# A change to a kernel

A Trainium2 kernel in raw Bass for eight cores. Each change is traced through the code before it is run; then its result is given, and at the end why.

## The inputs

From the reference program:

~~~python
kernel_name = 'mk_xattn_ffn_d2_seqx_r4_8a31a8'
~~~

The reference program's inputs, by name, type and shape, before any split over the cores:

~~~text
x: float32 [16, 256, 256]
ctx_768: float32 [16, 256, 192]
mask_BxS_bk0: bool [16, 256]
L0_xattn_q_w: float32 [256, 256]
L0_xattn_q_b: float32 [256]
L0_xattn_kv_w: float32 [192, 512]
L0_xattn_kv_b: float32 [512]
L0_xattn_proj_w: float32 [256, 256]
L0_xattn_proj_b: float32 [256]
L0_ffn_w_gate: float32 [704, 256]
L0_ffn_w_up: float32 [704, 256]
L0_ffn_w_down: float32 [256, 704]
L1_xattn_Wq: float32 [256, 256]
L1_xattn_Wkv: float32 [512, 192]
L1_ffn_ternary_weight: int32 [256, 256]
L1_ffn_bias: float32 [256]
L1_ffn_act_scale: float32 []
~~~

## The kernel

This version passes the check below. Parts that the changes do not touch are left out, as marked.

~~~python
from contextlib import ExitStack
import concourse.bass as bass
from concourse import mybir
F32 = mybir.dt.float32
F16 = mybir.dt.float16
I32 = mybir.dt.int32
U8 = mybir.dt.uint8
ALU = mybir.AluOpType
ACT = mybir.ActivationFunctionType
AX_X = mybir.AxisListType.X
CORES = 8
P = 128
BATCH, N, C = 16, 256, 256
B = BATCH // CORES
CC = 192
H, D = 16, 16
I = 704
BLK = 16
T = N // P
KC = C // P
CK = CC // 2
IC = 6
# ... lines 23 to 30 stand in the diff
EPS = 1e-5
# ... lines 32 to 40 stand in the diff
    rep = lambda a: a.unsqueeze(2).to_broadcast([P, n, BLK])
    need(step(vec.tensor_reduce(amax, wide(src), AX_X, ALU.max, apply_absolute_value=True)))
    need(step(vec.tensor_scalar(scale, amax, 1.0 / 6.0, 1e-12, ALU.mult, ALU.max)))
    s_inv = step(vec.reciprocal(inv, scale))
    s_scaled = step(vec.tensor_scalar(scaled, scale, gain, None, ALU.mult))
    need(s_inv)
    s_xn = step(vec.tensor_tensor(wide(f0), wide(src), rep(inv), ALU.mult))
    need(s_scaled)
# ... lines 49 to 55 left out
    need(s_sh)
    step(vec.tensor_tensor(sl16, scaled, sh, ALU.subtract))
    s_sh16 = step(vec.tensor_copy(sh16, sh))
    need(s_t)
    s_sum = step(vec.scalar_tensor_tensor(f0, f0, 1.0 - 2.0 ** -22, f1, ALU.mult, ALU.add))
    need(s_sum)
    s_grid = step(vec.tensor_tensor(r16, f0, f1, ALU.subtract))
    need(s_grid)
# ... lines 64 to 71 stand in the diff
        sems = {}
        def sem(name):
            if name not in sems:
                sems[name] = ctx.enter_context(nc.semaphore(name))
            return sems[name]
        def sb(name, shape, dt=F32):
            return ctx.enter_context(nc.sbuf_tensor(name, shape, dt))
        def per_batch(name, shape, dt=F32):
            return [sb(f"{name}{b}", shape, dt) for b in batches]
        banks = ctx.enter_context(nc.psum_tensor("banks", [P, 8, 512], F32))
        bank = lambda n: banks[:, n, :]
# ... lines 83 to 87 left out
        w_kv0 = sb("w_kv0", [P, 2, 2 * C])
# ... lines 89 to 96 left out
        qb = sb("qb", [P, 2])
# ... lines 98 to 113 left out
        ctxT = per_batch("ctxT", [CK + 1, 2, N])
        m_in = per_batch("m_in", [P, T], U8)
        m_f = per_batch("m_f", [P, T])
        y = per_batch("y", [P, T, C])
        stats = {s: per_batch(f"stats_{s}", [P, T, 6]) for s in "PFQL"}
        mean_var = {s: per_batch(f"mean_var_{s}", [P, T, 2]) for s in "PFQL"}
        var_eps = {s: per_batch(f"var_eps_{s}", [P, T]) for s in "PFQL"}
        rstd = {s: per_batch(f"rstd_{s}", [P, T]) for s in "PFQL"}
# ... lines 122 to 134 stand in the diff
        x3b = per_batch("x3b", [P, T, C])
        f_grid = sb("f_grid", [P, T * C], F16)
        f_lo = per_batch("f_scale_lo", [P, 96], F16)
        f_q = per_batch("f_q", [P, 2, T, C], F16)
        f_qT = per_batch("f_qT", [P, 2, KC, N], F16)
# ... lines 140 to 144 left out
        l_x = [f_q[b][:, 0, :, :] for b in batches]
        l_xT = [f_qT[b][:, 0, :, :] for b in batches]
        fills = []
# ... lines 148 to 154 stand in the diff
                pe.wait_ge(sem(f"bank_read{at(name) % SHARED}"), at(name) // SHARED)
        def filled(ins, name):
            ins.then_inc(sem(f"bank_filled{at(name) % SHARED}"), 1)
        def wait_filled(eng, name):
            eng.wait_ge(sem(f"bank_filled{at(name) % SHARED}"), at(name) // SHARED + 1)
        def read(ins, name):
            ins.then_inc(sem(f"bank_read{at(name) % SHARED}"), 1)
        def wait_read(eng, name):
            eng.wait_ge(sem(f"bank_read{at(name) % SHARED}"), at(name) // SHARED + 1)
        rounds = [(l, b) for l in (0, 1) for b in batches]
        round_of = lambda l, b: rounds.index((l, b))
        halves_of = lambda name, rows=P: bank_of(name)[0:rows, :].rearrange("p (c n) -> p c n", c=2)
        block = ctx.enter_context(nc.Block())
        @block.tensor
        def _(pe):
            def transpose32(name, src):
                take_bank(pe, name)
                for c in range(KC):
                    for t in range(T):
                        last = nc.tensor.transpose(bank_of(name)[:, c * N + t * P:c * N + (t + 1) * P],
                                                   src[:, t, c * P:(c + 1) * P], ident[:, :])
                filled(last, name)
            def transpose16(name, srcs, rows=P):
                take_bank(pe, name)
                t16 = bank_of(name).bitcast(F16)
                for n, s in enumerate(srcs):
                    last = nc.tensor.transpose(t16[0:rows, n * P:(n + 1) * P], s, ident16[:, :])
                filled(last, name)
            def features(name, w, xT, rows):
                take_bank(pe, name)
                for m in range(2):
                    for c in range(2):
                        last = nc.tensor.matmul(bank_of(name)[:, m * N:(m + 1) * N],
# ... lines 188 to 190 left out
            def tokens(name, xT, w, rows, col):
                take_bank(pe, name)
                for t in range(T):
                    for c in range(2):
                        last = nc.tensor.matmul(bank_of(name)[:, t * C:(t + 1) * C],
                                                xT[0:rows[c], c, t * P:(t + 1) * P], w[0:rows[c], c, col:col + C],
                                                start=(c == 0), stop=(c == 1))
                filled(last, name)
            def product(dst, a, b, chunks):
                terms = [(p_a, p_b, c) for c in chunks for p_a, p_b in ((0, 0), (1, 0), (0, 1))]
                for n, (p_a, p_b, c) in enumerate(terms):
                    last = nc.tensor.matmul(dst, a(p_a, c), b(p_b, c), start=(n == 0), stop=(n == len(terms) - 1))
                return last
            def weight_t(n, p, k):
                pe.wait_ge(sem(("w_hi_ready", "w_lo_ready")[p]), n + 1)
                at_ = lambda c: (c * KC + k) * P if n < 2 else (k * IC + c) * P
                transpose16(f"W{n}{p}{k}", [w_parts[n % 2][:, p, at_(c):at_(c) + P] for c in range(IC)])
            def weight(n):
# ... lines 209 to 262 stand in the diff
                for t in range(T):
                    name = f"O{l}{b}{t}"
                    take_bank(pe, name)
                    for g in range(4):
                        last = nc.tensor.transpose(bank_of(name)[:, g * P:(g + 1) * P],
                                                   oT[:, g, t * P:(t + 1) * P], ident[:, :])
                    filled(last, name)
# ... lines 270 to 295 left out
            def down(t, b):
                name = f"DN{t}{b}"
                for p in range(2):
                    wait_read(pe, f"H{t}{p}{b}")
# ... lines 300 to 313 left out
            def linear(b):
# ... lines 315 to 317 left out
                take_bank(pe, name)
                for t in range(T):
                    for c in range(KC):
                        last = nc.tensor.matmul(bank_of(name)[:, t * C:(t + 1) * C],
# ... lines 322 to 333 stand in the diff
            for b in batches:
                pe.wait_ge(sem(f"loaded_ctx{b}"), 16)
                features(f"k0{b}", w_kv0, ctxT[b], (CK + 1, CK))
                pe.wait_ge(sem("loaded_q0"), 16)
                pe.wait_ge(sem(f"P_y{b}"), T)
# ... lines 339 to 372 stand in the diff
            gate_or_up("U", 0, 0, 0)
            o_rows(0, 1)
            weight_t(2, 1, 0)
            gate_or_up("G", 0, 1, 0)
            weight_t(2, 1, 1)
            gate_or_up("U", 0, 1, 0)
            project(1)
            tokens("v11", ctxT[1], w_kv1, (CK, CK), C)
# ... lines 381 to 391 left out
            query1_features(0)
            down(0, 1)
# ... lines 394 to 422 stand in the diff
        @block.sync
# ... lines 424 to 447 stand in the diff
                             ).then_inc(sem("out_stored"), 16)
            whole = I // P * P
            for b in batches:
                load(f"ctx{b}", ctxT[b][0:CK, :, :], ctx_t[b].rearrange("(c k) n -> k c n", k=CK))
                if b == 0:
                    load("kv0", w_kv0[0:CK, :, :], kv_w.rearrange("(c p) n -> p c n", p=CK))
                    load("kv0", w_kv0[CK:CK + 1, 0, :], kv_b.unsqueeze(0))
                load(f"x{b}", xr[b][:, :, :], x[b].rearrange("(t p) c -> p t c", p=P))
            load("q0", w_q0[:, :, :], q_w.rearrange("(c p) n -> p c n", p=P))
            with nc.allow_non_contiguous_dma(reason="256 biases, once"):
                load("qb", qb[:, :], q_b.rearrange("(c p) -> p c", p=P))
            sp.wait_ge(sem("pad_zeroed"), 2)
            load("gate", nat["gate"][:, 0:IC - 1, :], w_gate[0:whole, :].rearrange("(c p) n -> p c n", p=P))
# ... lines 461 to 486 stand in the diff
        @block.scalar
        def _(act):
            def load(name, dst, src):
                act.dma_start(dst, src).then_inc(sem(f"loaded_{name}"), 16)
            def copy(name, dst, src):
                wait_filled(act, name)
                read(nc.scalar.activation(dst, src, ACT.Copy), name)
            def parts_hi(w, l, b):
                name = f"{w}{l}{b}"
# ... lines 496 to 510 stand in the diff
                wait_filled(act, name)
                nc.scalar.activation(v_aug[l][b][:, :, :, 0:D],
                                     bank_of(name).rearrange("p (t h d) -> p t h d", t=T, h=H), ACT.Copy
                                     ).then_inc(sem(f"v_ready{l}{b}"), 1)
                act.wait_ge(sem(f"v_ready{l}{b}"), 1)
                act.sem_inc(sem(f"bank_read{at(name) % SHARED}"), 1)
            def weight_part(n, p, k):
                name = f"W{n}{p}{k}"
                t16 = bank_of(name).bitcast(F16)
                if n < 2:
                    copy(name, w_gu[:, p, k, n * I:(n + 1) * I], t16[:, 0:I])
                else:
                    copy(name, w_dn[:, p, :, k * P:(k + 1) * P],
                         t16[:, 0:IP].rearrange("p (c m) -> p c m", c=IC))
            def weight(n):
# ... lines 526 to 540 stand in the diff
                    wait_filled(act, "O{}{}{}".format(*rounds[r - 1], T - 1))
                act.wait_ge(sem("pv_done"), 4 * r + 2 * half + 2)
                nc.scalar.activation(oT[:, 2 * half:2 * half + 2, :],
                                     bank(O_BANK).rearrange("p (g n) -> p g n", g=2), ACT.Copy
                                     ).then_inc(sem("o_bank_read"), 1)
            def copy_max(l, b, f):
                copy(f"M{l}{b}{f}", m_T[l][b][:, f, :], bank_of(f"M{l}{b}{f}").bitcast(F16)[0:H, 0:N])
# ... lines 548 to 562 left out
            def quantized(b):
                copy(f"FT{b}", f_qT[b][:, :, :, :].rearrange("p a c n -> p (a c n)"), bank_of(f"FT{b}").bitcast(F16))
            def bring_table(func):
                nc.scalar.activation(rstd["P"][0][:, :], rstd["P"][1][:, :], func)
            def integers(b):
                copy(f"XI{b}", l_xT[b][:, :, :].rearrange("p c n -> p (c n)"),
                     bank_of(f"XI{b}").bitcast(F16)[:, 0:KC * N])
            for b in batches:
# ... lines 571 to 578 stand in the diff
            load("q1", w_q1[:, :, :], wq1_t.rearrange("(c p) n -> p c n", p=P))
            load("t", nat_t[:, :, :], wt_t.rearrange("(c p) n -> p c n", p=P))
            load("b1", b1[:, :], bias1.partition_broadcast(P))
            load("asc", asc[:, :], act_scale.partition_broadcast(P))
            with nc.allow_non_contiguous_dma(reason="256 bytes a sequence"):
                for b in batches:
# ... lines 585 to 612 stand in the diff
                weight_part(2, c, 1)
            transposed("OX1", 1)
            values_in(1, 1)
# ... lines 616 to 629 left out
            hidden(1, 1)
# ... lines 631 to 654 stand in the diff
            def inverse_deviation(s, b):
                pool.wait_ge(sem(f"{s}_ve{b}"), 1)
                nc.gpsimd.tensor_tensor(rstd[s][b][:, :], var_eps[s][b][:, :], minus_half[:, :], ALU.pow
                                        ).then_inc(sem(f"{s}_rstd{b}"), 1)
            def lo_product(lo, grid, scale, n):
                wide = lambda a: a.rearrange("p (b k) -> p b k", k=BLK)
                return nc.gpsimd.tensor_tensor(wide(lo), wide(grid),
                                               scale[:, 0:n].unsqueeze(2).to_broadcast([P, n, BLK]), ALU.mult)
            def weight(n, name, meanwhile=lambda: None):
                b3 = lambda a: a.rearrange("p (b k) -> p b k", k=BLK)
                src = nat[name][:, :, :].rearrange("p c n -> p (c n)")
                pool.wait_ge(sem("w_inv_ready"), n + 1)
                nc.gpsimd.tensor_tensor(b3(wf0[:, :]), b3(src), w_inv[n][:, :].unsqueeze(2).to_broadcast(
                    [P, IC * C // BLK, BLK]), ALU.mult).then_inc(sem("w_xn_ready"), 1)
                if n == 0:
                    pool.wait_ge(sem("w_xn_ready"), 1)
                    nc.gpsimd.memset(nat["down"][:, :, I:IP], 0.0).then_inc(sem("down_padded"), 1)
                meanwhile()
                pool.wait_ge(sem("w_step_ready"), n + 1)
                nc.gpsimd.tensor_tensor(wf0[:, :], wf0[:, :], wf1[:, :], ALU.add).then_inc(sem("w_rounded"), 1)
                pool.wait_ge(sem("w_rounded"), n + 1)
                nc.gpsimd.tensor_tensor(w_grid[n % 2][:, :], wf0[:, :], wf1[:, :], ALU.subtract
                                        ).then_inc(sem("w_grid_ready"), 1)
# ... lines 678 to 692 left out
            def biased(b):
                pool.wait_ge(sem("loaded_pb"), 16)
                pool.wait_ge(sem(f"P_y{b}"), T)
                for t in range(T):
                    ins = nc.gpsimd.tensor_tensor(xr[b][:, t, :], xr[b][:, t, :], pb[:, :], ALU.add)
                ins.then_inc(sem(f"xb_ready{b}"), 1)
            def add_bias(b):
                pool.wait_ge(sem("loaded_b1"), 16)
                pool.wait_ge(sem(f"x3_ready{b}"), T)
                for t in range(T):
                    ins = nc.gpsimd.tensor_tensor(x3b[b][:, t, :], xr[b][:, t, :], b1[:, :], ALU.add)
                ins.then_inc(sem(f"x3b_ready{b}"), 1)
# ... lines 705 to 711 left out
                                        ).then_inc(sem("ident_ready"), 1)
# ... lines 713 to 722 stand in the diff
            pool.wait_ge(sem("v_aug_zeroed"), 2 * B)
            for l in (0, 1):
                for b in batches:
                    nc.gpsimd.memset(v_aug[l][b][:, :, :, D:D + 1], 1.0).then_inc(sem("v_aug_ones"), 1)
            weight(0, "gate")
            weight_products(0)
            weight(1, "up", lambda: [biased(b) for b in batches])
# ... lines 730 to 748 left out
        def _(dve):
            chain = [0]
            def step(ins):
                chain[0] += 1
                ins.then_inc(sem("dve_chain"), 1)
                return chain[0]
            def need(n):
                dve.wait_ge(sem("dve_chain"), n)
            def normalize(s, src, b, factor=None, meanwhile=lambda: None):
# ... lines 758 to 760 left out
                for t in range(T):
                    need(aggr[t])
                    last = step(nc.vector.bn_aggr(mean_var[s][b][:, t, :], stats[s][b][:, t, :]))
# ... lines 764 to 769 left out
                if factor is not None:
                    last = step(nc.vector.tensor_tensor(rstd_f[s][b][:, :], r[:, :], factor, ALU.mult))
                    r = rstd_f[s][b]
                    need(last)
                for t in range(T):
                    nc.vector.tensor_scalar(y[b][:, t, :], src[:, t, :], mean_var[s][b][:, t, 0:1],
                                            r[:, t:t + 1], ALU.subtract, ALU.mult).then_inc(sem(f"{s}_y{b}"), 1)
            def parts_lo(w, l, b):
                name = f"{w}{l}{b}"
                dve.wait_ge(sem(f"{w}{l}_hi{b}"), 1)
                hi, lo = parts[w][b][:, 0, :, :], parts[w][b][:, 1, :, :]
                if name[0:2] == "q0":
                    for m in range(2):
                        ins = nc.vector.scalar_tensor_tensor(lo[:, m, :], bank_of(name)[:, m * N:(m + 1) * N],
                                                             qb[:, m:m + 1], hi[:, m, :], ALU.add, ALU.subtract)
                else:
                    ins = nc.vector.tensor_tensor(lo, halves_of(name), hi, ALU.subtract)
                read(ins, name)
            def weight_scale(n, name):
                dve.wait_ge(sem(f"loaded_{name}"), 16 if n == 2 else 32)
                amax, scale, t1, sh, scaled = [c[:, :] for c in w_small]
                src = nat[name][:, :, :].rearrange("p c n -> p (c n)").rearrange("p (b k) -> p b k", k=BLK)
# ... lines 792 to 800 left out
                need(step(vec.scalar_tensor_tensor(t1, scaled, 2.0 ** 15 + 1, scaled, ALU.mult, ALU.subtract)))
                need(step(vec.scalar_tensor_tensor(sh, scaled, 2.0 ** 15 + 1, t1, ALU.mult, ALU.subtract)))
                vec.tensor_tensor(w_lo[n][:, :], scaled, sh, ALU.subtract)
                vec.tensor_copy(w_hi[n][:, :], sh).then_inc(sem("w_scale_ready"), 1)
            def weight_step(n):
                dve.wait_ge(sem("w_xn_ready"), n + 1)
                need(step(nc.vector.tensor_scalar(wf1[:, :].bitcast(I32), wf0[:, :].bitcast(I32), 0x7F800000, None,
# ... lines 808 to 828 stand in the diff
                    wait_filled(dve, name)
                    o = bank_of(name).rearrange("p (h c) -> p h c", c=HB)
                    need(step(nc.vector.reciprocal(rsum[b][:, t, :], o[:, :, D])))
                    if l == 1:
                        wait_filled(dve, f"OX{b}")
                    nc.vector.tensor_tensor(o_n[b][:, t, :].rearrange("p (h d) -> p h d", h=H), o[:, :, 0:D],
                                            rsum[b][:, t, :].unsqueeze(2).to_broadcast([P, H, D]), ALU.mult
# ... lines 836 to 840 left out
                    dve.sem_inc(sem(f"bank_read{at(name) % SHARED}"), 1)
# ... lines 842 to 858 left out
            def hidden(t, c, b):
                wait_read(dve, f"G{t}{c}{b}")
# ... lines 861 to 866 left out
                dve.sem_inc(sem(f"bank_read{at(name) % SHARED}"), 1)
            def quantize_hidden(t, b):
                dve.wait_ge(sem(f"hid_ready{b}"), 2 * t + 2)
                if b > 0:
                    dve.wait_ge(sem(f"hq_lo{b - 1}"), t + 1)
                    for p in range(2):
                        wait_filled(dve, f"H{t}{p}{b - 1}")
# ... lines 874 to 896 left out
            def result(b):
                wait_filled(dve, f"LF{b}")
                dve.wait_ge(sem(f"x3b_ready{b}"), 1)
                nc.vector.scalar_tensor_tensor(
                    y[b][:, :, :].rearrange("p t c -> p (t c)"), bank_of(f"LF{b}"), asc[:, 0:1],
                    x3b[b][:, :, :].rearrange("p t c -> p (t c)"), ALU.mult, ALU.add).then_inc(sem(f"res_ready{b}"), 1)
                dve.wait_ge(sem(f"res_ready{b}"), 1)
# ... lines 904 to 910 stand in the diff
                if b == 0:
                    parts_lo("k", 0, b)
            parts_lo("q", 0, 0)
            weight_scale(0, "gate")
# ... lines 915 to 927 stand in the diff
            quantize_input(0)
# ... lines 929 to 931 left out
            need(step(nc.vector.tensor_scalar(asc[:, :], asc[:, :], 1e-5, None, ALU.max)))
            need(step(nc.vector.reciprocal(asc_inv[:, :], asc[:, :])))
# ... lines 934 to 953 left out
            parts_lo("k", 1, 1)
# ... lines 955 to 964 stand in the diff
            outputs(1, 1)
            integers(1)
            result(1)
_INS = ["x", "ctx_768", "mask_BxS_bk0", "L0_xattn_q_w", "L0_xattn_q_b", "L0_xattn_kv_w", "L0_xattn_kv_b",
        "L0_xattn_proj_w", "L0_xattn_proj_b", "L0_ffn_w_gate", "L0_ffn_w_up", "L0_ffn_w_down", "L1_xattn_Wq",
# ... lines 970 to 975 stand in the diff
    from concourse import mybir as _mybir
# ... lines 977 to 979 left out
    for name in _INS:
        a = _np.asarray(inputs[name])
        if name in _TRANSPOSED:
# ... lines 983 to 988 stand in the diff
                part = part.view(_np.int32)
            arrays[f"in_{name}"] = part
        args.append(nc.dram_tensor(f"in_{name}", part.shape, _mybir.dt.from_np(part.dtype),
                                   kind="ExternalInput").ap())
    args.append(nc.dram_tensor("out_0", (B, N, C), F32, kind="ExternalOutput").ap())
# ... lines 994 to 996 left out
~~~

## The check

Each version is built for the chip and then run in the instruction-level simulator with its race detector on. The run must end, and the outputs must be finite and agree with the reference within bounds. A version can fail by a data race, a semaphore race, a deadlock, NaN or inf, wrong values, a read of memory that it has not written, or a refusal by the build. The simulator fills memory that was never written with NaN and refuses most reads of bytes that still belong to an earlier tile. The race detector takes semaphore waits and drains, with what follows from them, as order. Queue order serves between TensorE's matmuls and transposes, except in the row-tile case below; on another engine it does not order a compute instruction's write after an earlier compute instruction's read, whatever the distance. It also counts as data races, when nothing orders them, two engines on one PSUM bank and 32-partition quadrant, reads included; two matmuls from different row tiles of one tiling mode into one bank and quadrant; and two Pool instructions in which different Q7 cores both read or both write the same 16 partitions, the cores being counted from each operand's start partition. A wait on an engine's compute instruction covers its earlier compute instructions. Most reads of SBUF or PSUM bytes last written under another tensor's name are refused, padding included.

## Change 1, to the kernel above

~~~diff
--- before.py
+++ after.py
@@ -23,8 +23,11 @@
 IP = IC * P
 GC = I // 2
 HB = 32
-SROW = 4 * D
-MROW = 96
+NP = H // 2
+HALF = NP // 2
+HROW = P // 2
+SROW = 3 * D
+MROW = SROW + 2
 MSC = 64.0
 MSC_PAIR = 2.0 ** 41 * (1 + 0x5400 / 2.0 ** 23)
 SCALE = float(D) ** -0.5
@@ -32,9 +35,9 @@
 WS = 64.0
 HS = 16.0
 MAGIC = 1.5 * 2.0 ** 23
-SHARED = 3
-FIRST_SHARED = 5
-O_BANK = 4
+SHARED = 7
+O_BANK = 7
+LAG = 7
 def fp4_quantize(vec, step, need, src, n, small, f0, f1, r16, hi, gain, product=None):
     amax, scale, inv, t1, sh, scaled, sh16, sl16 = [c[:, 0:n] for c in small]
     wide = lambda a: a.rearrange("p (b k) -> p b k", k=BLK)
@@ -64,8 +67,6 @@
     return vec.tensor_tensor(wide(hi), wide(r16), rep(sh16), ALU.mult)
 def two_layers(nc, x, ctx_t, mask, q_w, q_b, kv_w, kv_b, proj_w, proj_b, w_gate, w_up, w_down,
                wq1_t, wkv1_t, wt_t, bias1, act_scale, out):
-    parts_dram = {(w, l, b): nc.dram_tensor(f"{w}{l}{b}_parts", [2, H, D, N], F16, kind="Internal").ap()
-                  for w in "qk" for l in (0, 1) for b in range(B)}
     mask = mask.bitcast(U8)
     batches = range(B)
     with ExitStack() as ctx:
@@ -122,13 +123,12 @@
         rstd_f = {s: per_batch(f"rstd_f_{s}", [P, T]) for s in "QL"}
         yT = per_batch("yT", [P, KC, N])
         parts = {w: per_batch(f"{w}_parts", [P, 2, 2, N], F16) for w in "qk"}
-        stack = {w: per_batch(f"{w}_stack", [P, H, N], F16) for w in "qk"}
+        stack = {w: per_batch(f"{w}_stack", [P, NP, N], F16) for w in "qk"}
         v_aug = [per_batch(f"v_aug{l}", [P, T, H, HB]) for l in (0, 1)]
-        negmax = [per_batch(f"negmax{l}", [P, T, H]) for l in (0, 1)]
-        m_parts = [per_batch(f"m_parts{l}", [P, 2, T, 2, H // 2], F16) for l in (0, 1)]
+        negmax = [per_batch(f"negmax{l}", [P, T, 2, NP]) for l in (0, 1)]
+        m_parts = [per_batch(f"m_parts{l}", [P, 2, T, 2, 2, HALF], F16) for l in (0, 1)]
         m_T = [per_batch(f"m_T{l}", [H, 2, N], F16) for l in (0, 1)]
         probs = sb("probs", [P, 8, T * N])
-        max_rows = probs[0:2, 0:H * N // 2 // (T * N), :].rearrange("p s n -> p (s n)").bitcast(F16)
         oT = sb("oT", [P, 4, N])
         rsum = per_batch("rsum", [P, T, H])
         o_n = per_batch("o_n", [P, T, C])
@@ -148,7 +148,7 @@
         def at(name):
             return fills.index(name)
         def bank_of(name):
-            return bank(FIRST_SHARED + at(name) % SHARED)
+            return bank(at(name) % SHARED)
         def take_bank(pe, name):
             fills.append(name)
             if at(name) >= SHARED:
@@ -209,54 +209,64 @@
                 for p in range(2):
                     for k in range(2):
                         weight_t(n, p, k)
-            def scores(l, b, ns):
-                for n in ns:
-                    t, pair, g = n % T, n // T, round_of(l, b) * 16 + n
-                    if g >= 2:
-                        pe.wait_ge(sem("max_taken"), g - 1)
-                    for k in range(2):
-                        h = 2 * pair + k
-                        last = nc.tensor.matmul(bank(g % 2)[:, k * N:(k + 1) * N],
-                                                stack["q"][b][0:MROW, h, t * P:(t + 1) * P],
-                                                stack["k"][b][0:MROW, h, :], start=True, stop=True)
-                    last.then_inc(sem("scores_ready"), 1)
-            def scores_t(l, b, h):
-                g = round_of(l, b) * H + h
-                if g >= 2:
-                    pe.wait_ge(sem("probs_ready"), g - 1)
+            def scores(l, b, p):
+                names = [f"S{l}{b}{2 * p + j}" for j in range(2)]
+                for name in names:
+                    take_bank(pe, name)
+                for t in range(T):
+                    for j, name in enumerate(names):
+                        rows = slice(j * HROW, j * HROW + SROW)
+                        last = nc.tensor.matmul(bank_of(name)[:, t * N:(t + 1) * N],
+                                                stack["q"][b][rows, p, t * P:(t + 1) * P],
+                                                stack["k"][b][rows, p, :], start=True, stop=True)
+                        if t == T - 1:
+                            filled(last, name)
+            def scores_t(l, b, p):
+                if p % HALF == 0:
+                    pe.wait_ge(sem(f"m_stack{l}{b}{p // HALF}"), 32)
+                    pe.wait_ge(sem(f"ones_set{b}"), 1)
+                names = [f"T{l}{b}{2 * p + j}" for j in range(2)]
+                for name in names:
+                    take_bank(pe, name)
                 for c in range(T):
-                    last = nc.tensor.matmul(bank(2 + h % 2)[:, c * N:(c + 1) * N],
-                                            stack["k"][b][:, h, c * P:(c + 1) * P],
-                                            stack["q"][b][:, h, :], start=True, stop=True)
-                last.then_inc(sem("sT_filled"), 1)
-            def values(l, b, g, c):
+                    for j, name in enumerate(names):
+                        rows = slice(j * HROW, j * HROW + MROW)
+                        last = nc.tensor.matmul(bank_of(name)[:, c * N:(c + 1) * N],
+                                                stack["k"][b][rows, p, c * P:(c + 1) * P],
+                                                stack["q"][b][rows, p, :], start=True, stop=True)
+                        if c == T - 1:
+                            filled(last, name)
+            def values(l, b, g):
                 G = round_of(l, b) * 4 + g
-                if c == 0:
-                    pe.wait_ge(sem("probs_ready"), 4 * G + 4)
-                    if G >= 2 and G % 2 == 0:
-                        pe.wait_ge(sem("o_bank_read"), G // 2)
-                for j in range(4):
-                    h = 4 * g + j
-                    last = nc.tensor.matmul(bank(O_BANK)[j * HB:(j + 1) * HB, (g % 2) * N:(g % 2 + 1) * N],
-                                            v_aug[l][b][:, c, h, :], probs[:, h % 8, c * N:(c + 1) * N],
-                                            start=(c == 0), stop=(c == T - 1), skip_group_check=True)
-                if c == T - 1:
-                    last.then_inc(sem("pv_done"), 1)
-            def attend(l, b, g, between=()):
-                if g in (0, 2):
-                    pe.wait_ge(sem(f"m_stack{l}{b}{g // 2}"), 16)
                 if g == 0:
                     pe.wait_ge(sem(f"v_ready{l}{b}"), 1)
                 for j in range(4):
-                    if g < 4:
-                        scores_t(l, b, 4 * g + j)
-                    if j < len(between):
-                        between[j]()
-                    if g > 0 and j in (1, 2):
-                        values(l, b, g - 1, j - 1)
+                    wait_read(pe, f"T{l}{b}{4 * g + j}")
+                if G >= 2 and G % 2 == 0:
+                    pe.wait_ge(sem("o_bank_read"), G // 2)
+                for c in range(T):
+                    for j in range(4):
+                        h = 4 * g + j
+                        last = nc.tensor.matmul(bank(O_BANK)[j * HB:(j + 1) * HB, (g % 2) * N:(g % 2 + 1) * N],
+                                                v_aug[l][b][:, c, h, :], probs[:, h % 8, c * N:(c + 1) * N],
+                                                start=(c == 0), stop=(c == T - 1), skip_group_check=True)
+                last.then_inc(sem("pv_done"), 1)
+            def attend(l, n):
+                if n < B * NP:
+                    if n % NP == 0:
+                        stack_ready(l, n // NP)
+                    scores(l, n // NP, n % NP)
+                if n % HALF == 0 and 0 < n <= B * NP:
+                    u = n // HALF - 1
+                    max_t(l, u // 2, u % 2)
+                m = n - LAG
+                if 0 <= m < B * NP:
+                    scores_t(l, m // NP, m % NP)
+                if m % 2 == 0 and 2 <= m <= B * NP:
+                    values(l, (m - 2) // NP, (m - 2) % NP // 2)
             def max_t(l, b, f):
                 pe.wait_ge(sem(f"m_parts_ready{l}{b}"), f + 1)
-                transpose16(f"M{l}{b}{f}", [m_parts[l][b][:, f, t, :, :].rearrange("p c h -> p (c h)")
+                transpose16(f"M{l}{b}{f}", [m_parts[l][b][:, f, t].rearrange("p j c h -> p (j c h)")
                                             for t in range(T)], H)
             def o_rows(l, b):
                 pe.wait_ge(sem("o_bank_read"), 2 * (round_of(l, b) + 1))
@@ -322,12 +332,9 @@
                                                 l_xT[b][:, c, t * P:(t + 1) * P], w_t[:, c, :],
                                                 start=(c == 0), stop=(c == KC - 1))
                 filled(last, name)
-            def stacks_ready(l, b):
+            def stack_ready(l, b):
                 for w in "kq":
-                    pe.wait_ge(sem(f"{w}{l}_stack{b}"), 64)
-                pe.wait_ge(sem(f"rows_set{b}"), 16)
-                pe.wait_ge(sem(f"stack_zeroed{b}"), 2)
-            step = lambda l, b, n: lambda: scores(l, b, [n])
+                    pe.wait_ge(sem(f"{w}{l}_stack{b}"), 96)
             pe.wait_ge(sem("ctx_ones"), B)
             pe.wait_ge(sem("loaded_kv0"), 32)
             pe.wait_ge(sem("ident_ready"), 2)
@@ -339,34 +346,32 @@
                 transpose32(f"PX{b}", y[b])
                 wait_read(pe, f"PX{b}")
                 features(f"q0{b}", w_q0, yT[b], (P, P))
-            for b in batches:
-                tokens(f"v0{b}", ctxT[b], w_kv0, (CK + 1, CK), C)
-            stacks_ready(0, 0)
-            scores(0, 0, range(0, 9))
+            attend(0, 0)
+            attend(0, 1)
+            tokens("v00", ctxT[0], w_kv0, (CK + 1, CK), C)
+            attend(0, 2)
+            attend(0, 3)
+            tokens("v01", ctxT[1], w_kv0, (CK + 1, CK), C)
+            attend(0, 4)
+            attend(0, 5)
             pe.wait_ge(sem("loaded_kv1"), 16)
             tokens("v10", ctxT[0], w_kv1, (CK, CK), C)
-            max_t(0, 0, 0)
-            scores(0, 0, range(9, 16))
-            stacks_ready(0, 1)
-            scores(0, 1, range(0, 2))
-            max_t(0, 0, 1)
-            attend(0, 0, 0, [step(0, 1, n) for n in range(2, 5)])
-            attend(0, 0, 1, [step(0, 1, n) for n in range(5, 8)])
-            weight(0)
-            max_t(0, 1, 0)
-            attend(0, 0, 2, [step(0, 1, n) for n in range(8, 11)])
-            attend(0, 0, 3, [step(0, 1, n) for n in range(11, 14)])
-            attend(0, 0, 4, [step(0, 1, n) for n in range(14, 16)])
+            for n in range(6, 11):
+                attend(0, n)
+            for n, p, k in ((11, 0, 0), (12, 0, 1), (13, 1, 0), (14, 1, 1)):
+                weight_t(0, p, k)
+                attend(0, n)
+            attend(0, 15)
+            attend(0, 16)
+            attend(0, 17)
             o_rows(0, 0)
-            max_t(0, 1, 1)
-            attend(0, 1, 0)
+            for n in range(18, 21):
+                attend(0, n)
             project(0)
-            attend(0, 1, 1)
+            for n in range(21, 24):
+                attend(0, n)
             weight(1)
-            attend(0, 1, 2)
-            attend(0, 1, 3)
             gate_up(0)
-            attend(0, 1, 4)
             weight_t(2, 0, 0)
             gate_or_up("G", 0, 0, 0)
             weight_t(2, 0, 1)
@@ -394,29 +399,21 @@
             features("k11", w_kv1, ctxT[1], (CK, CK))
             hidden_t(1, 1)
             down(1, 1)
-            stacks_ready(1, 0)
-            scores(1, 0, range(0, 2))
+            attend(1, 0)
+            attend(1, 1)
             query1(1)
-            scores(1, 0, range(2, 4))
+            attend(1, 2)
             query1_features(1)
-            scores(1, 0, range(4, 9))
-            max_t(1, 0, 0)
-            scores(1, 0, range(9, 16))
-            attend(1, 0, 0, [lambda: None, lambda: stacks_ready(1, 1), step(1, 1, 0), step(1, 1, 1)])
-            max_t(1, 0, 1)
-            attend(1, 0, 1, [step(1, 1, n) for n in range(2, 5)])
-            attend(1, 0, 2, [step(1, 1, n) for n in range(5, 9)])
-            attend(1, 0, 3, [step(1, 1, 9), lambda: max_t(1, 1, 0), step(1, 1, 10), step(1, 1, 11)])
-            attend(1, 0, 4, [step(1, 1, n) for n in range(12, 16)])
+            for n in range(3, 18):
+                attend(1, n)
             o_rows(1, 0)
-            attend(1, 1, 0)
-            max_t(1, 1, 1)
-            attend(1, 1, 1)
+            for n in range(18, 21):
+                attend(1, n)
             integers_t(0)
-            attend(1, 1, 2)
+            attend(1, 21)
             linear(0)
-            attend(1, 1, 3)
-            attend(1, 1, 4)
+            for n in range(22, 24):
+                attend(1, n)
             o_rows(1, 1)
             integers_t(1)
             linear(1)
@@ -424,24 +421,29 @@
         def _(sp):
             def load(name, dst, src):
                 sp.dma_start(dst, src).then_inc(sem(f"loaded_{name}"), 16)
-            def store_parts(w, l, b):
-                wait_read(sp, f"{w}{l}{b}")
-                sp.dma_start(parts_dram[w, l, b].rearrange("c (m h) d t -> (h d) c m t", m=2),
-                             parts[w][b][:, :, :, :]).then_inc(sem(f"{w}{l}_stored{b}"), 16)
             def fill_stack(w, l, b):
-                sp.wait_ge(sem(f"stack_zeroed{b}"), 2)
-                sp.wait_ge(sem(f"{w}{l}_stored{b}"), 16)
-                if l > 0:
-                    sp.wait_ge(sem("sT_filled"), H * (round_of(0, b) + 1))
-                for s in range(4):
-                    part = s % 2 if w == "k" else s // 2
-                    sp.dma_start(stack[w][b][s * D:(s + 1) * D, :, :],
-                                 parts_dram[w, l, b][part].rearrange("h d t -> d h t")
-                                 ).then_inc(sem(f"{w}{l}_stack{b}"), 16)
+                if l == 0:
+                    if w == "k":
+                        sp.wait_ge(sem(f"ones_set{b}"), 1)
+                else:
+                    for j in range(2):
+                        wait_read(sp, f"T0{b}{H - 2 + j}")
+                for part in range(2):
+                    if part == 0:
+                        sp.wait_ge(sem(f"{w}{l}_hi{b}"), 2 if (w, l) == ("q", 0) else 1)
+                    else:
+                        wait_read(sp, f"{w}{l}{b}")
+                    for s in {("k", 0): (0, 1), ("k", 1): (2,), ("q", 0): (0, 2), ("q", 1): (1,)}[w, part]:
+                        for j in range(2):
+                            row = j * HROW + s * D
+                            sp.dma_start(stack[w][b][row:row + D, :, :], parts[w][b][:, part, j, :]
+                                         ).then_inc(sem(f"{w}{l}_stack{b}"), 16)
             def load_max(l, b, f):
                 wait_read(sp, f"M{l}{b}{f}")
-                sp.dma_start(stack["q"][b][MROW:MROW + 2, f * H // 2:(f + 1) * H // 2, :],
-                             m_T[l][b][:, f, :]).then_inc(sem(f"m_stack{l}{b}{f}"), 16)
+                for j in range(2):
+                    row = j * HROW + SROW
+                    sp.dma_start(stack["q"][b][row:row + 2, f * HALF:(f + 1) * HALF, :],
+                                 m_T[l][b][j * H // 2:(j + 1) * H // 2, f, :]).then_inc(sem(f"m_stack{l}{b}{f}"), 16)
             def store(b):
                 sp.wait_ge(sem(f"res_ready{b}"), 1)
                 sp.dma_start(out[b].rearrange("(t p) c -> p t c", p=P), y[b][:, :, :]
@@ -461,26 +463,18 @@
             load("gate", nat["gate"][0:I - whole, IC - 1, :], w_gate[whole:I, :])
             load("up", nat["up"][:, 0:IC - 1, :], w_up[0:whole, :].rearrange("(c p) n -> p c n", p=P))
             load("up", nat["up"][0:I - whole, IC - 1, :], w_up[whole:I, :])
-            sp.wait_ge(sem("max_rows_set"), 1)
             for b in batches:
                 for w in "kq":
-                    store_parts(w, 0, b)
                     fill_stack(w, 0, b)
-                    if w == "k":
-                        sp.dma_start(stack["k"][b][MROW:MROW + 2, :, :], max_rows.rearrange("p (h n) -> p h n", h=H)
-                                     ).then_inc(sem(f"rows_set{b}"), 16)
             for b in batches:
                 for f in range(2):
                     load_max(0, b, f)
             for w, b in (("k", 0), ("q", 0), ("k", 1)):
-                store_parts(w, 1, b)
                 fill_stack(w, 1, b)
-            store_parts("q", 1, 1)
-            load_max(1, 0, 0)
             fill_stack("q", 1, 1)
-            load_max(1, 0, 1)
-            for f in range(2):
-                load_max(1, 1, f)
+            for b in batches:
+                for f in range(2):
+                    load_max(1, b, f)
             for b in batches:
                 store(b)
             sp.wait_ge(sem("out_stored"), 16 * B)
@@ -496,15 +490,14 @@
                 wait_filled(act, name)
                 hi = parts[w][b][:, 0, :, :]
                 if l > 0:
-                    act.wait_ge(sem(f"{w}0_stored{b}"), 16)
+                    act.wait_ge(sem(f"{w}0_stack{b}"), 96)
                 if name[0:2] == "q0":
                     act.wait_ge(sem("loaded_qb"), 16)
                     for m in range(2):
-                        ins = nc.scalar.activation(hi[:, m, :], bank_of(name)[:, m * N:(m + 1) * N],
-                                                   ACT.Identity, bias=qb[:, m:m + 1])
+                        nc.scalar.activation(hi[:, m, :], bank_of(name)[:, m * N:(m + 1) * N], ACT.Identity,
+                                             bias=qb[:, m:m + 1]).then_inc(sem(f"{w}{l}_hi{b}"), 1)
                 else:
-                    ins = nc.scalar.activation(hi, halves_of(name), ACT.Copy)
-                ins.then_inc(sem(f"{w}{l}_hi{b}"), 1)
+                    nc.scalar.activation(hi, halves_of(name), ACT.Copy).then_inc(sem(f"{w}{l}_hi{b}"), 1)
             def values_in(l, b):
                 act.wait_ge(sem("v_aug_ones"), 2 * B)
                 name = f"v{l}{b}"
@@ -526,15 +519,24 @@
                 for p in range(2):
                     for k in range(2):
                         weight_part(n, p, k)
-            def exp(l, b, g, heads=range(4)):
-                for h in (4 * g + j for j in heads):
-                    n = round_of(l, b) * H + h
-                    act.wait_ge(sem("sT_filled"), n + 1)
-                    G = n // 4
-                    if n % 4 == 0 and G >= 2:
+            def exp(l, b, p):
+                for h in (2 * p, 2 * p + 1):
+                    name = f"T{l}{b}{h}"
+                    G = round_of(l, b) * 4 + h // 4
+                    wait_filled(act, name)
+                    if h % 4 == 0 and G >= 2:
                         act.wait_ge(sem("pv_done"), G - 1)
-                    nc.scalar.activation(probs[:, h % 8, :], bank(2 + h % 2), ACT.Exp, scale=SCALE
-                                         ).then_inc(sem("probs_ready"), 1)
+                    read(nc.scalar.activation(probs[:, h % 8, :], bank_of(name), ACT.Exp, scale=SCALE), name)
+            def attend(l, n):
+                if n % HALF == 0 and 0 < n <= B * NP:
+                    u = n // HALF - 1
+                    copy_max(l, u // 2, u % 2)
+                m = n - LAG
+                if 0 <= m < B * NP:
+                    exp(l, m // NP, m % NP)
+                if m >= 5 and (m - 5) % HALF == 0:
+                    u = (m - 5) // HALF
+                    copy_o(l, u // 2, u % 2)
             def copy_o(l, b, half):
                 r = round_of(l, b)
                 if r > 0:
@@ -571,8 +573,6 @@
                 parts_hi("k", 0, b)
                 transposed(f"PX{b}", b)
                 parts_hi("q", 0, b)
-            for b in batches:
-                values_in(0, b)
             load("kv1", w_kv1[0:CK, :, :], wkv1_t.rearrange("(c p) n -> p c n", p=CK))
             load("pj", w_pj[:, :, :], proj_w.rearrange("(c p) n -> p c n", p=P))
             load("pb", pb[:, :], proj_b.partition_broadcast(P))
@@ -585,28 +585,25 @@
                     load(f"m{b}", m_in[b][:, :], mask[b].rearrange("(t p) -> p t", p=P))
             act.wait_ge(sem("down_padded"), 1)
             load("down", nat["down"][:, :, 0:I], w_down.rearrange("(c p) n -> p c n", p=P))
+            values_in(0, 0)
+            values_in(0, 1)
+            for n in range(4, 6):
+                attend(0, n)
             values_in(1, 0)
-            copy_max(0, 0, 0)
-            copy_max(0, 0, 1)
-            exp(0, 0, 0)
-            exp(0, 0, 1)
-            weight(0)
-            copy_max(0, 1, 0)
-            exp(0, 0, 2)
-            copy_o(0, 0, 0)
-            exp(0, 0, 3)
-            copy_o(0, 0, 1)
-            copy_max(0, 1, 1)
-            exp(0, 1, 0)
+            for n in range(6, 11):
+                attend(0, n)
+            for n, p, k in ((11, 0, 0), (12, 0, 1), (13, 1, 0), (14, 1, 1)):
+                weight_part(0, p, k)
+                attend(0, n)
+            for n in range(15, 21):
+                attend(0, n)
             transposed("OX0", 0)
-            exp(0, 1, 1)
+            for n in range(21, 24):
+                attend(0, n)
             weight(1)
-            exp(0, 1, 2)
-            copy_o(0, 1, 0)
-            exp(0, 1, 3)
             quantized(0)
             bring_table(ACT.Silu)
-            copy_o(0, 1, 1)
+            attend(0, 24)
             for c in range(2):
                 weight_part(2, c, 0)
                 silu_of(0, c, 0)
@@ -631,24 +628,11 @@
             bring_table(ACT.Exp)
             transposed("QX1", 1)
             parts_hi("q", 1, 1)
-            copy_max(1, 0, 0)
-            exp(1, 0, 0)
-            copy_max(1, 0, 1)
-            exp(1, 0, 1)
-            exp(1, 0, 2)
-            copy_o(1, 0, 0)
-            exp(1, 0, 3, range(0, 2))
-            copy_max(1, 1, 0)
-            exp(1, 0, 3, range(2, 4))
-            copy_o(1, 0, 1)
-            exp(1, 1, 0)
-            copy_max(1, 1, 1)
-            exp(1, 1, 1)
+            for n in range(4, 21):
+                attend(1, n)
             integers(0)
-            exp(1, 1, 2)
-            copy_o(1, 1, 0)
-            exp(1, 1, 3)
-            copy_o(1, 1, 1)
+            for n in range(21, 25):
+                attend(1, n)
             integers(1)
         @block.gpsimd
         def _(pool):
@@ -713,10 +697,8 @@
             nc.gpsimd.memset(nat["gate"][:, IC - 1, :], 0.0).then_inc(sem("pad_zeroed"), 1)
             nc.gpsimd.memset(nat["up"][:, IC - 1, :], 0.0).then_inc(sem("pad_zeroed"), 1)
             for b in batches:
-                for w in "kq":
-                    nc.gpsimd.memset(stack[w][b][:, :, :].bitcast(F32), 0.0).then_inc(sem(f"stack_zeroed{b}"), 1)
-                    if w == "k":
-                        inverse_deviation("P", b)
+                nc.gpsimd.memset(stack["k"][b][:, :, :].bitcast(F32), MSC_PAIR).then_inc(sem(f"ones_set{b}"), 1)
+                inverse_deviation("P", b)
             for l in (0, 1):
                 for b in batches:
                     nc.gpsimd.memset(v_aug[l][b][:, :, :, D:HB], 0.0).then_inc(sem("v_aug_zeroed"), 1)
@@ -808,21 +790,23 @@
                                                   ALU.bitwise_and)))
                 nc.vector.tensor_scalar(wf1[:, :], wf1[:, :], 1.5 * 2.0 ** 22, 1.5 * 2.0 ** 22, ALU.mult, ALU.max
                                         ).then_inc(sem("w_step_ready"), 1)
-            def maxima(l, b, ns):
-                for n in ns:
-                    t, pair, g = n % T, n // T, round_of(l, b) * 16 + n
-                    dve.wait_ge(sem("scores_ready"), g + 1)
-                    nc.vector.tensor_reduce(negmax[l][b][:, t, 2 * pair:2 * pair + 2],
-                                            bank(g % 2).rearrange("p (h k) -> p h k", h=2), AX_X, ALU.max,
-                                            negate=True).then_inc(sem("max_taken"), 1)
-                    if n in (7, 15):
-                        max_parts(l, b, n // 8)
+            def maxima(l, b, f):
+                for p in range(f * HALF, (f + 1) * HALF):
+                    for j in range(2):
+                        name = f"S{l}{b}{2 * p + j}"
+                        wait_filled(dve, name)
+                        read(nc.vector.tensor_reduce(negmax[l][b][:, :, j, p],
+                                                     bank_of(name).rearrange("p (t k) -> p t k", t=T), AX_X,
+                                                     ALU.max, negate=True), name)
+                max_parts(l, b, f)
             def max_parts(l, b, f):
-                dve.wait_ge(sem("max_taken"), round_of(l, b) * 16 + 8 * f + 8)
-                dst, src = m_parts[l][b][:, f], negmax[l][b][:, :, f * H // 2:(f + 1) * H // 2]
-                need(step(nc.vector.tensor_scalar(dst[:, :, 0, :], src, 1.0 / MSC, None, ALU.mult)))
-                nc.vector.scalar_tensor_tensor(dst[:, :, 1, :], src, 1.0 / MSC, dst[:, :, 0, :],
-                                               ALU.mult, ALU.subtract).then_inc(sem(f"m_parts_ready{l}{b}"), 1)
+                for h in range(f * H // 2, (f + 1) * H // 2):
+                    wait_read(dve, f"S{l}{b}{h}")
+                src = negmax[l][b][:, :, :, f * HALF:(f + 1) * HALF].rearrange("p t j h -> p (t j) h")
+                hi, lo = [m_parts[l][b][:, f, :, :, c, :].rearrange("p t j h -> p (t j) h") for c in range(2)]
+                need(step(nc.vector.tensor_scalar(hi, src, 1.0 / MSC, None, ALU.mult)))
+                nc.vector.scalar_tensor_tensor(lo, src, 1.0 / MSC, hi, ALU.mult, ALU.subtract
+                                               ).then_inc(sem(f"m_parts_ready{l}{b}"), 1)
             def outputs(l, b):
                 for t in range(T):
                     name = f"O{l}{b}{t}"
@@ -904,7 +888,6 @@
                 dve.sem_inc(sem(f"bank_read{at(f'LF{b}') % SHARED}"), 1)
             for b in batches:
                 nc.vector.memset(ctxT[b][CK:CK + 1, 0, :], 1.0).then_inc(sem("ctx_ones"), 1)
-            nc.vector.memset(max_rows.bitcast(F32), MSC_PAIR).then_inc(sem("max_rows_set"), 1)
             for b in batches:
                 dve.wait_ge(sem(f"loaded_x{b}"), 16)
                 normalize("P", xr[b], b)
@@ -915,13 +898,13 @@
             parts_lo("k", 0, 1)
             parts_lo("q", 0, 1)
             weight_step(0)
-            maxima(0, 0, range(0, 8))
+            maxima(0, 0, 0)
             weight_scale(1, "up")
-            maxima(0, 0, range(8, 16))
+            maxima(0, 0, 1)
             weight_step(1)
-            maxima(0, 1, range(0, 8))
+            maxima(0, 1, 0)
             weight_scale(2, "down")
-            maxima(0, 1, range(8, 16))
+            maxima(0, 1, 1)
             weight_step(2)
             outputs(0, 0)
             add_projection(0)
@@ -955,10 +938,10 @@
             add_down(0, 1)
             add_down(1, 1)
             query1(1)
-            maxima(1, 0, range(0, 4))
             parts_lo("q", 1, 1)
-            maxima(1, 0, range(4, 16))
-            maxima(1, 1, range(0, 16))
+            for b in batches:
+                for f in range(2):
+                    maxima(1, b, f)
             outputs(1, 0)
             integers(0)
             result(0)
@@ -970,6 +953,7 @@
         "L1_xattn_Wkv", "L1_ffn_ternary_weight", "L1_ffn_bias", "L1_ffn_act_scale"]
 _SPLIT = _INS[0:3]
 _TRANSPOSED = ["ctx_768", "L1_xattn_Wq", "L1_xattn_Wkv", "L1_ffn_ternary_weight"]
+_PAIRED = ["L0_xattn_q_w", "L0_xattn_q_b", "L0_xattn_kv_w", "L0_xattn_kv_b", "L1_xattn_Wq", "L1_xattn_Wkv"]
 def kernel(**inputs):
     import numpy as _np
     import concourse.bacc as _bacc
@@ -983,6 +967,9 @@
             a = _np.swapaxes(a, -1, -2)
         if name == "L1_ffn_act_scale":
             a = a.reshape(1)
+        if name in _PAIRED:
+            a = _np.concatenate([a[..., 0:C].reshape(a.shape[:-1] + (NP, 2, D)).swapaxes(-1, -3)
+                                 .swapaxes(-2, -3).reshape(a.shape[:-1] + (C,)), a[..., C:]], axis=-1)
         for core, arrays in enumerate(per_core):
             part = _np.ascontiguousarray(a[core * B:(core + 1) * B] if name in _SPLIT else a)
             if part.dtype == _np.bool_:
~~~

### Trace

1. Hunks in order.
 - Constants: `NP`=8, `HALF`=4, `HROW`=64, `SROW`=48, `MROW`=50; `SHARED`=7, `O_BANK`=7, `LAG`=7.
 - The DRAM `parts_dram` goes.
 - `stack` shrinks to [128,8,256] F16; `negmax` and `m_parts` gain a pair axis; `max_rows` goes.
 - `bank_of` uses banks 0..6.
 - PE: `scores`, `scores_t`, `values`, `attend` use named fills S/T; `max_t` follows the new pair axis; `stack_ready` waits for 96; the order changes.
 - SP: `fill_stack` copies SBUF to SBUF from `parts`; `load_max` issues two DMAs.
 - ACT: `parts_hi` waits on `{w}0_stack{b}` and, for q0, increments `q0_hi{b}` once per m; `exp`, `attend` and the order change.
 - Pool: `ones_set{b}` replaces `stack_zeroed{b}`.
 - DVE: `maxima`, `max_parts` and the order change.
 - Host: `_PAIRED` permutes weight columns.

2. Banks. Fills 0..6 occupy banks 0..6 and `O_BANK` is 7, so `banks` has eight in use without overlap. PE appends k00, PX0, q00, k01, PX1, q01 (0..5), then S000 (6), S001 (7). S001 takes bank 0 with `take_bank` waiting `bank_read0` >= 1, the read of k00 by DVE `parts_lo("k",0,0)`. S002 (8) waits for PX0, S003 (9) for q00, v00 (10) for k01. All those readers sit before the S and v readers in their queues, so this start has no cycle.

3. Row tiles. `scores` puts j=0 on rows 0..47 and j=1 on rows 64..111, two row tiles. Do they share a bank? Names S..0 and S..1 are consecutive fills, thus different banks modulo 7. Reuse of a bank passes through `bank_read`. Closed by `names = [f"S{l}{b}{2 * p + j}" for j in range(2)]`.

4. Stack DMAs. For k, part 0 goes to s = 0, 1 and part 1 to s = 2; with two j each that is 4+2=6 DMAs, 96 in all, matching `pe.wait_ge(sem(f"{w}{l}_stack{b}"), 96)`. For q, s = 0, 2 and then 1, again 96. Products by s are k_hi·q_hi, k_hi·q_lo, k_lo·q_hi, the three terms wanted.

5. Layout of those DMAs. The destination is [16,8,256] and the source [128,256]. `_PAIRED` turns (8,2,16) into (2,16,8), so a channel is j*128 + d*8 + p; partition d*8+p flattens to (d,p), the destination order. The removed `load_max` line paired [2,8,256] with [16,256] in the same manner, so the form is one that the earlier version built. kv columns beyond C stay as they were, so `values` keeps head order.

6. Maximum rows. `m_parts[:, f, t]` flattens to (j c h), 16 columns; `m_T` rows j*8..j*8+7 are (c,h) and go to stack rows 48..49 or 112..113, heads f*4..f*4+3. Two DMAs of 16 give the 32 that `scores_t` waits for. The k rows 48..49 and 112..113 come from the `MSC_PAIR` memset, ordered before the k DMAs by `ones_set{b}`. No unwritten row is read: `scores` stops at 48 and `scores_t` at 50.

7. Reuse of the stack and parts in layer 1. `fill_stack` waits for the reads of T0b14 and T0b15; ACT incremented them after PE filled them, which covers the earlier PE reads. `parts_hi` waits `{w}0_stack{b}` >= 96 before rewriting `parts`, so all six source reads have finished. Ordered.

8. The split increment in `parts_hi`. For q0 it is now
 `nc.scalar.activation(hi[:, m, :], bank_of(name)[:, m * N:(m + 1) * N], ACT.Identity, bias=qb[:, m:m + 1]).then_inc(sem(f"{w}{l}_hi{b}"), 1)`
 inside `for m in range(2)`. Value 1 means that m=0 finished; value 2 means both. SP was adapted: `2 if (w, l) == ("q", 0) else 1`. Who else waits on it? DVE `parts_lo`, which no hunk touches: `dve.wait_ge(sem(f"{w}{l}_hi{b}"), 1)`.

9. Run of `parts_lo("q", 0, 0)`. The wait is met by the m=0 activation. DVE then issues m=0: it reads q00's bank 2, columns 0..255, and `hi[:, 0, :]`. At that moment ACT's m=1 activation may be reading bank 2, columns 256..511, and writing `hi[:, 1, :]`. Both engines are on all four quadrants of bank 2; the Trainium skill's PSUM page says that two engines reading one bank and quadrant collide even at disjoint columns. DVE then issues m=1, which reads `hi[:, 1, :]`, the bytes ACT's second activation writes, again with no wait on value 2.

10. Could another wait order these? Between `parts_lo`'s wait and its two instructions there is none; the whole function is printed. Earlier in the DVE queue stand the `normalize` calls and `parts_lo("k", 0, 0)`. The latter depends on `k0_hi0`, which ACT increments before q00. The second `normalize` depends on Pool's `P_rstd1` and loaded x, as far as printed lines go; part of `normalize` is left out. The next ACT event on DVE's path, `k0_hi1` in `parts_lo("k", 0, 1)`, comes after `parts_lo("q", 0, 0)`. Nothing printed covers the second activation. ACT's own FIFO order gives DVE no completion of it.

11. The same thing happens for b=1: `q0_hi1` reaches 1 after m=0, and `parts_lo("q", 0, 1)` starts. Moreover `read(ins, name)` frees the bank from DVE's side alone, which formerly implied ACT was finished. For layer 1, `name[0:2]` is "q1", a single activation, and value 1 is right; k likewise.

12. Remaining places. `exp` waits `pv_done` >= G-1 at each group of four heads from G=2; head slots are h % 8, so group G rewrites the slots of group G-2, whose completion is value G-1. `values` waits for four T reads, so `probs` is written. `max_parts` waits for the S reads, covering `negmax`. `tensor_reduce` input is PSUM and output SBUF, legal for VectorE. SBUF use falls. A full deadlock proof over every fill is not needed for the first failure, which lies at q00, the third fill.

13. Weighing. The build shows no plain refusal. The earliest fault is in the q0 split of batch 0: the increment became two steps, SP's wait followed, DVE's stayed at 1. The missing order is in the program, so a detector working from waits meets it on any schedule, both as a bank conflict on q00 and as an unordered read of `hi[:, 1, :]`. Finite wrong values could follow, but the race is reported first. The forecast is a data race.

Verdict before the run: it fails with a data race (chance of passing: 4 in 100).

### Result

The version failed with a data race.

~~~text
PsumBankConflict: PSUM bank conflict (core 0): DVE READ(banks) and the earlier Activation READ(banks) both use PSUM bank 2, partitions 0-31, and nothing orders them: the earlier instruction is Activation instruction #4 and engine DVE is only synchronized with Activation instructions through #3.
Prior Instruction I-1387 : ACT Activation out=[dt.float16@q_parts0_set+256:[[1024, 128], [1, 256]]] in=[dt.float32@banks_set+1280:[[4096, 128], [1, 256]], dt.float32@qb_set+1:[[2, 128], [1, 1]], 1, 0] func=ActivationFunctionType.Identity  update:S[q0_hi0]++1
Current Instruction I-1834 : DVE TensorScalarPtr wait:S[q0_hi0]>=1 out=[dt.float16@q_parts0_set+512:[[1024, 128], [1, 256]]] in=[dt.float32@banks_set+1024:[[4096, 128], [1, 256]], dt.float32@qb_set:[[2, 128], [1, 1]], dt.float16@q_parts0_set:[[1024, 128], [1, 256]]] op0=AluOpType.add reverse0=False op1=AluOpType.subtract reverse1=False apply_transpose=False is_tensor_scalar_addr=False is_scalar_tensor_tensor=True is_tensor_tensor_scan=False negate_second_output=False 
~~~

## Trying a fix

Steps 8 to 11 found it. Activation I-1387 reads `banks_set+1280` for m=1, while DVE I-1834 reads `banks_set+1024` for m=0 after only `q0_hi0`>=1. `parts_lo` must wait for 2 before its loop; waiting m+1 inside would leave this bank conflict.

~~~diff
--- before.py
+++ after.py
@@ -759,5 +759,5 @@
             def parts_lo(w, l, b):
                 name = f"{w}{l}{b}"
-                dve.wait_ge(sem(f"{w}{l}_hi{b}"), 1)
+                dve.wait_ge(sem(f"{w}{l}_hi{b}"), 2 if (w, l) == ("q", 0) else 1)
                 hi, lo = parts[w][b][:, 0, :, :], parts[w][b][:, 1, :, :]
                 if name[0:2] == "q0":
~~~

Count 2 comes only after both q0 activations, so it orders their reads of the bank and both writes of `hi` before DVE, for both batches. ACT raises the count twice without needing DVE in between, so the wait adds no cycle; all other names keep count 1. What remains is a second fault in the new stack copies or attention order that this one hid, which the trace did not find. Chance of passing: 87 in 100.

The patched version deadlocked.

~~~text
DeadlockException: Deadlock detected!
simulate(): machine quiescent with 31 timeline(s) still parked — deadlock:
  core 0 I-1354: parked on SemWait { wait: SyncWait { sync_type: semaphore, id: 181, ant_name: Some("q1_hi1"), wait_mode: sem_ge_imm, wait_value: Some(1), wait_reg: None }, receive_overhead_ns: 0 }
  core 0 I-1601: parked on SemWait { wait: SyncWait { sync_type: semaphore, id: 119, ant_name: Some("bank_filled6"), wait_mode: sem_ge_imm, wait_value: Some(20), wait_reg: None }, receive_overhead_ns: 4 }
  core 0 I-1792: parked on SemWait { wait: SyncWait { sync_type: semaphore, id: 220, ant_name: Some("L_ve0"), wait_mode: sem_ge_imm, wait_value: Some(1), wait_reg: None }, receive_overhead_ns: 35 }
  core 0 I-1794: parked on DeviceAcquire { device: Engine { engine: Pool, component: WAIT_STAGE }, role: OTHER, parts: DeviceParts { mask: 65535, mode: 0 } }
[cut]
~~~

### A second try, on top of the first

The race is gone; a deadlock it hid shows in layer 1. PE fills S100 to S103, QX1, S104, S105, then q11. With `SHARED` 7, q11 takes S100's bank, so `take_bank` waits for S100's reader, `maxima(1, 0, 0)`. DVE has that after `parts_lo("q", 1, 1)`, which waits for `q1_hi1`, hence for q11: a cycle. Counting the fills, partly from left-out lines, S100 is likely 132 and q11 139, matching `bank_filled6`>=20, likely ACT's wait in `parts_hi`. SP is parked on `q1_hi1`; Pool's `L_ve0` comes later in DVE. The output is cut. The change moved every maximum behind `parts_lo`; `maxima(1, 0, range(0, 4))` stood before it. One repair is to let q11 fill without S100's read. Placing `query1_features(1)` before `attend(1, 2)` does so and keeps the grouped maxima whole, with no change to DVE.

~~~diff
--- before.py
+++ after.py
@@ -403,6 +403,6 @@
             attend(1, 1)
             query1(1)
+            query1_features(1)
             attend(1, 2)
-            query1_features(1)
             for n in range(3, 18):
                 attend(1, n)
~~~

q11 becomes the sixth fill from S100, so its bank's previous user precedes S100 and is likely read before DVE reaches `parts_lo`. S105 then takes S100's bank, but q11 is already filled, so DVE can reach the maxima. Fills from S106 on keep their numbers, and S104 and S105 stay in different banks. The unrun tail of layer 1, with the integer and output steps among the attention steps, is the remaining risk. Chance of passing: 87 in 100.

The patched version passed the check.

The run confirms both patches together: order on q0 for both batches, and no deadlock or further fault; the patched version was not run on a chip. They cure the faults. S104 and S105 lose their place ahead of q11. Moving `maxima(1, 0, 0)` before `parts_lo("q", 1, 1)` on DVE looks like another place to mend, untried. The fill numbers and the readers of earlier banks rested on left-out lines, as the second try says.

## Why change 1 failed

Two rules decide the case. The first is on the Trainium skill's PSUM page: two engines on one bank and quadrant collide, reads against reads of disjoint columns included. Before the change a single increment followed the loop over m, so value 1 meant that both halves were done. On a chip the harm comes if the two overlap: that page reports `PSUM_COLLISION` and mostly wrong data for colliding readers.

The second is a rule of queues over shared banks: a fill waits for the read of the fill `SHARED` places before it, so that read must not stand, in its engine's queue, behind an instruction that needs the new fill. Before the change the score tiles had banks 0 and 1 to themselves, apart from the shared ones. The bank of q11 therefore never waited for a maximum. The score steps ahead of q11 in the PE queue did wait, on `max_taken`, for the maxima of the first two steps, but `maxima(1, 0, range(0, 4))` stood ahead of `parts_lo("q", 1, 1)` on DVE, so those waits closed no cycle. The change put both kinds of fill in one ring.

The trace in hindsight. Step 8 decided the first failure, by finding the untouched wait for 1 beside a semaphore that now counts to 2; step 9 named the very pair of the message. Step 10 rested partly on left-out lines of `normalize`; the message settles that doubt for batch 0, since DVE is synchronized only through Activation #3. Step 6 has one slip: it says heads f*4..f*4+3, but the second axis of `stack` counts head pairs, so with the row half j the entries belong to heads 2p+j for pairs p = f*4..f*4+3; the fault does not turn on it.

Step 11 names the same fault for batch 1 and the early release of the bank by `read(ins, name)`. No run reported these; the patched version has neither, because its wait for 2 covers every b of q0.

Step 2 checked the bank ring for cycles only at its start, and step 12 left the rest undone as not needed for the first failure. The verdict stood, but the first try's run then ended in a deadlock in layer 1, where q11 comes seven fills after S100. The same check, repeated at each place where another kind of fill stands among the scores, would have found it.

To carry over. When one semaphore increment after a loop becomes one per iteration, look up every wait on that semaphore, those in untouched functions on other engines too, and check that each count still means the whole loop is done. Reads by two engines of disjoint columns in one PSUM bank and quadrant still need that order. When fills come to share one ring of banks, compare each fill with the one that last held its bank, along the whole program: that one's reader must not stand behind an instruction that needs the new fill.
